# A change to a kernel

A Trainium2 kernel in raw Bass. Each change is traced through the code before it is run; then its result is given, and at the end why.

## The inputs

From the reference program:

~~~python
kernel_name = 'mk_conv_seq_d2_conv_nchw256_r4_32205c'
_drawn_inputs = setup_inputs
def setup_inputs(seed: int=0):
    np.random.seed(seed)
    _w = jnp.asarray
    def _rec_inputs():
        import jax
        import jax.numpy as jnp
        _gk = jax.random.key(seed)
        x = -0.000125 + 0.9999 * jax.random.normal(jax.random.fold_in(_gk, 1), (8, 64, 32, 32), jnp.float32)
        return x
    x = _rec_inputs()
    def _L0_conv_setup():
        import jax, jax.numpy as jnp
        import numpy as np
        HEADS = 8
        DIM_HEAD = 32
        EPS = 1e-05
        key = jax.random.key(seed)
        ks = jax.random.split(key, 4)
        dim = 64
        hidden = HEADS * DIM_HEAD
        x = jax.random.normal(ks[0], (8, dim, 32, 32), dtype=jnp.float32)
        g = jnp.ones((1, dim, 1, 1), jnp.float32)
        b = jnp.zeros((1, dim, 1, 1), jnp.float32)
        w_qkv = jax.random.normal(ks[1], (3 * hidden, dim), dtype=jnp.float32) * dim ** (-0.5)
        w_out = jax.random.normal(ks[2], (dim, hidden), dtype=jnp.float32) * hidden ** (-0.5)
        b_out = jnp.zeros((dim,), jnp.float32)
        return {'x': x, 'g': g, 'b': b, 'w_qkv': w_qkv, 'w_out': w_out, 'b_out': b_out}
    _L0_conv_all = _L0_conv_setup()
    _L0_conv_in = {k: v for k, v in _L0_conv_all.items() if k in ('g', 'b', 'w_qkv', 'w_out', 'b_out')}
    del _L0_conv_all
    def _L1_conv_setup():
        import jax, jax.numpy as jnp
        import numpy as np
        from jax import lax
        BN_EPS = 1e-05
        key = jax.random.key(seed)
        k1, k2 = jax.random.split(key)
        B, C, H, Wd = (32, 64, 56, 56)
        x = jax.random.normal(k1, (B, C, H, Wd), dtype=jnp.float32)
        W = jax.random.normal(k2, (C, C, 3, 3), dtype=jnp.float32) * 0.05
        gamma = jnp.ones((C,), dtype=jnp.float32)
        beta = jnp.zeros((C,), dtype=jnp.float32)
        return {'x': x, 'W': W, 'gamma': gamma, 'beta': beta}
    _L1_conv_all = _L1_conv_setup()
    _L1_conv_in = {k: v for k, v in _L1_conv_all.items() if k in ('W', 'gamma', 'beta')}
    del _L1_conv_all
    return {'x': x, 'L0_conv_g': _L0_conv_in['g'], 'L0_conv_b': _L0_conv_in['b'], 'L0_conv_w_qkv': _L0_conv_in['w_qkv'], 'L0_conv_w_out': _L0_conv_in['w_out'], 'L0_conv_b_out': _L0_conv_in['b_out'], 'L1_conv_W': _L1_conv_in['W'], 'L1_conv_gamma': _L1_conv_in['gamma'], 'L1_conv_beta': _L1_conv_in['beta']}
def setup_inputs(seed=0):
    import zlib
    import numpy as np
    out = dict(_drawn_inputs(seed))
    spreads = {'L0_conv_g': (1.0, 0.2),
     'L0_conv_b': (0.0, 0.1),
     'L0_conv_b_out': (0.0, 0.1),
     'L1_conv_gamma': (1.0, 0.2),
     'L1_conv_beta': (0.0, 0.1)}
    factors = {}
    for name, (base, spread) in spreads.items():
        noise = np.random.default_rng([zlib.crc32(name.encode()), seed]).standard_normal(out[name].shape)
        drawn = base * np.exp(spread * noise) if base else spread * noise
        out[name] = jnp.asarray(drawn.astype(out[name].dtype))
    for name, factor in factors.items():
        out[name] = (out[name] * factor).astype(out[name].dtype)
    return out
~~~

## The kernel

This version passes the check below.

~~~python
import concourse.bass as bass
from concourse import mybir
from contextlib import ExitStack
def attention_then_binary_conv(nc, x, ln_g, ln_b, w_qkv, w_out, b_out, conv_w, bn_gamma, bn_beta, out):
    f32, bf16, f16 = mybir.dt.float32, mybir.dt.bfloat16, mybir.dt.float16
    ALU, ACT, AX = mybir.AluOpType, mybir.ActivationFunctionType, mybir.AxisListType
    B, C, H, W = x.shape
    P = 128
    N = H * W
    HID = w_out.shape[1]
    DH = 32
    HEADS = HID // DH
    NT = HID // P
    HPT = P // DH
    PAIRS = B // 2
    BANK = 512
    HALVES = N // BANK
    UNITS = PAIRS * HALVES
    CH = N // P
    CPB = CH // HALVES
    TAPS = conv_w.shape[2] * conv_w.shape[3]
    ROWS = H // HALVES
    SCALE = float(DH) ** -0.5
    LN_EPS = BN_EPS = 1e-5
    LAST = B - 1
    WARM = 7
    x_d = x.rearrange("(q b) c h w -> q (b c) (h w)", b=2)
    out_d = out.rearrange("(q b) c h w -> q (b c) (h w)", b=2)
    w_d = w_qkv.rearrange("(k t p) i -> k p t i", k=3, p=P)
    with ExitStack() as ctx:
        def sb(name, shape, dt=f32):
            return ctx.enter_context(nc.sbuf_tensor(name, shape, dt))
        def sem(name):
            return ctx.enter_context(nc.semaphore(name))
        ident = sb("ident", [P, P])
        ident_bf = sb("ident_bf", [P, P], bf16)
        mean_mat = sb("mean_mat", [P, P])
        center_mat = sb("center_mat", [P, P])
        fold = sb("fold", [P, 2, C])
        unfold = sb("unfold", [P, P])
        eps = sb("eps", [P, 1])
        wk_in = sb("wk_in", [P, NT, 2, C])
        wq_in = sb("wq_in", [P, NT, 2, C])
        wv_in = sb("wv_in", [P, NT, 2, C])
        wo_in = sb("wo_in", [C, HID])
        wc_in = sb("wc_in", [C, C * TAPS])
        vec_rows = sb("vec_rows", [5, 2, C])
        vec = sb("vec", [P, 6])
        G_, B_, BO_, GA_, BE_, BS_ = range(6)
        wk_hi = sb("wk_hi", [P, NT, P], bf16)
        wk_lo = sb("wk_lo", [P, NT, P], bf16)
        wo_heads = sb("wo_heads", [P, NT, HPT, C])
        u_all = sb("u_all", [P, HEADS, C])
        wc_sign = sb("wc_sign", [C, TAPS, 2, C], bf16)
        wc_t = sb("wc_t", [P, 2, 6, C], bf16)
        X = sb("X", [P, PAIRS, N])
        XN = sb("XN", [P, PAIRS, N])
        sq = sb("sq", [P, 2, BANK])
        lnv = sb("lnv", [P, 2, BANK])
        rstd = sb("rstd", [P, 2, BANK])
        x_hi = sb("x_hi", [P, 2, N], bf16)
        x_lo = sb("x_lo", [P, 2, N], bf16)
        S = sb("S", [P, B, N], bf16)
        XT = sb("XT", [P, B, CH, 2, C], bf16)
        E = sb("E", [P, NT, N])
        et_hi = sb("et_hi", [P, NT, N], bf16)
        et_lo = sb("et_lo", [P, NT, N], bf16)
        negmax = sb("negmax", [P, NT])
        Z = sb("Z", [P, B, NT])
        rz = sb("rz", [P, NT])
        PT = sb("PT", [P, NT, P])
        R = sb("R", [P, NT, C])
        MM = sb("MM", [P, B, 2, C], bf16)
        SG = sb("SG", [P, B, H + 2, W + 2], bf16)
        Y = sb("Y", [P, PAIRS, N], f16)
        ST = sb("ST", [P, PAIRS, HALVES, 6])
        MV = sb("MV", [P, 2])
        FS = sb("FS", [P, 3])
        tiny = sb("tiny", [P, 6])
        T4 = sb("T4", [P, 4, BANK])
        ps = ctx.enter_context(nc.psum_tensor("ps", [P, 8, BANK], f32))
        def banks(a, n=2):
            return ps[:, a:a + n, :].rearrange("p a n -> p (a n)")
        pc = [ps[:, n, :] for n in range(4)]
        pv = [ps[:, 4, :], ps[:, 5, :]]
        xt_ps = [ps[:, 6, :].bitcast(bf16), ps[:, 7, :].bitcast(bf16)]
        k_ps = [banks(0), banks(2)]
        t_ps = [ps[:, 4, :], ps[:, 5, :]]
        d_ps = ps[:, 6, 0:NT * P]
        r_ps = ps[:, 7, 0:NT * C]
        m_ps = ps[:, 7, 256:256 + P]
        f_ps = [banks(0), banks(2)]
        c_ps = [banks(4), banks(6)]
        two = range(2)
        x_loaded = [sem(f"x_loaded{n}") for n in range(PAIRS + 1)]
        wk_loaded, wo_loaded, wc_loaded = sem("wk_loaded"), sem("wo_loaded"), sem("wc_loaded")
        wv_loaded, wq_loaded = sem("wv_loaded"), sem("wq_loaded")
        vec_loaded, vec_ready = sem("vec_loaded"), sem("vec_ready")
        zeroed, ident_ready, mats_ready = sem("zeroed"), sem("ident_ready"), sem("mats_ready")
        dve_const = sem("dve_const")
        wkt_done, wot_done, ct_done, u_done = sem("wkt_done"), sem("wot_done"), sem("ct_done"), sem("u_done")
        wkh_ready, wkl_ready, heads_ready, u_ready, wct_ready = (
            sem("wkh_ready"), sem("wkl_ready"), sem("heads_ready"), sem("u_ready"), sem("wct_ready"))
        wsign_ready = sem("wsign_ready")
        centered, squared, var_done, lnv_ready, rstd_ready = (
            sem("centered"), sem("squared"), sem("var_done"), sem("lnv_ready"), sem("rstd_ready"))
        scaled, hi_ready, lo_ready, xt_done = sem("scaled"), sem("hi_ready"), sem("lo_ready"), sem("xt_done")
        stacked = [sem(f"stacked{q}") for q in range(PAIRS)]
        xt_kept = [sem(f"xt_kept{s}") for s in two]
        k_ready = [sem(f"k_ready{t}") for t in two]
        max_ready = [sem(f"max_ready{t}") for t in two]
        exp_ready = [sem(f"exp_ready{t}") for t in two]
        et_done = [sem(f"et_done{h}") for h in two]
        eth_ready = [sem(f"eth_ready{h}") for h in two]
        etl_ready = [sem(f"etl_ready{h}") for h in two]
        d_done = [sem(f"d_done{t}") for t in two]
        pt_ready, r_done, rz_ready, r_ready, m_done, mm_ready = (
            sem("pt_ready"), sem("r_done"), sem("rz_ready"), sem("r_ready"), sem("m_done"), sem("mm_ready"))
        f_done = [sem(f"f_done{s}") for s in two]
        x1_ready = sem("x1_ready")
        sg_ready = sem("sg_ready")
        conv_done = [sem(f"conv_done{s}") for s in two]
        y_ready = sem("y_ready")
        st_ready = sem("st_ready")
        mv_ready, fold_done, bn_step, bn_act, affine_ready = (
            sem("mv_ready"), sem("fold_done"), sem("bn_step"), sem("bn_act"), sem("affine_ready"))
        t4_ready = sem("t4_ready")
        o_ready = sem("o_ready")
        stored = sem("stored")
        sg_zeroed = sem("sg_zeroed")
        shifted = [sem(f"shifted{q}") for q in range(PAIRS)]
        block = ctx.enter_context(nc.Block())
        @block.sync
        def _(sp):
            for h in range(HALVES):
                sp.dma_start(X[:, 0, h * BANK:(h + 1) * BANK], x_d[0, :, h * BANK:(h + 1) * BANK]
                             ).then_inc(x_loaded[h], 16)
            for q in range(1, PAIRS):
                sp.dma_start(X[:, q, :], x_d[q]).then_inc(x_loaded[q + 1], 16)
            for q in range(PAIRS):
                sp.wait_ge(hi_ready, 2 * q + 2)
                sp.dma_start(S[0:C, q * 2, :], x_hi[0:C, q % 2, :]).then_inc(stacked[q], 16)
                sp.dma_start(S[C:P, q * 2 + 1, :], x_hi[C:P, q % 2, :]).then_inc(stacked[q], 16)
                sp.wait_ge(lo_ready, 2 * q + 2)
                sp.dma_start(S[C:P, q * 2, :], x_lo[0:C, q % 2, :]).then_inc(stacked[q], 16)
                sp.dma_start(S[0:C, q * 2 + 1, :], x_lo[C:P, q % 2, :]).then_inc(stacked[q], 16)
            for q in range(PAIRS):
                sp.wait_ge(sg_ready, 2 * q + 2)
                sp.dma_start(SG[C:P, 2 * q, 0:H + 1, :], SG[0:C, 2 * q, 1:H + 2, :]).then_inc(shifted[q], 16)
                sp.dma_start(SG[0:C, 2 * q + 1, 0:H + 1, :], SG[C:P, 2 * q + 1, 1:H + 2, :]).then_inc(shifted[q], 16)
            for n in range(PAIRS * HALVES):
                q, h = n // HALVES, n % HALVES
                sp.wait_ge(o_ready, n + 1)
                sp.dma_start(out_d[q, :, h * BANK:(h + 1) * BANK], XN[:, q, h * BANK:(h + 1) * BANK]
                             ).then_inc(stored, 16)
            sp.wait_ge(stored, 16 * PAIRS * HALVES)
        @block.gpsimd
        def _(pool):
            nc.gpsimd.memset(ident[:], 0.0).then_inc(zeroed, 1)
            pool.wait_ge(zeroed, 1)
            nc.gpsimd.affine_select(out=ident[:], in_=ident[:], compare_op=ALU.not_equal, fill=1.0, base=0,
                                    pattern=[[-1, P]], channel_multiplier=1).then_inc(ident_ready, 1)
            for d in two:
                pool.dma_start(wk_in[:, :, d, :], w_d[1]).then_inc(wk_loaded, 16)
            pool.dma_start(wo_in[:], w_out).then_inc(wo_loaded, 16)
            nc.gpsimd.memset(wo_heads[:], 0.0).then_inc(zeroed, 1)
            for d in two:
                pool.dma_start(wv_in[:, :, d, :], w_d[2]).then_inc(wv_loaded, 16)
            pool.dma_start(wc_in[:], conv_w.rearrange("o i h w -> o (i h w)")).then_inc(wc_loaded, 16)
            nc.gpsimd.memset(wc_t[:], 0.0).then_inc(zeroed, 1)
            for d in two:
                pool.dma_start(wq_in[:, :, d, :], w_d[0]).then_inc(wq_loaded, 16)
            nc.gpsimd.memset(SG[:], 0.0).then_inc(sg_zeroed, 1)
        @block.scalar
        def _(act):
            nc.scalar.preload_act_table_set("natural_log_exp_and_others")
            for i, v in enumerate((ln_g.rearrange("a c h w -> a (c h w)"), ln_b.rearrange("a c h w -> a (c h w)"),
                                   b_out.unsqueeze(0), bn_gamma.unsqueeze(0), bn_beta.unsqueeze(0))):
                act.dma_start(vec_rows[i:i + 1], v.unsqueeze(1).broadcast_to([1, 2, C])).then_inc(vec_loaded, 16)
            def square(n):
                act.wait_ge(centered, n + 1)
                if n >= 2:
                    act.wait_ge(var_done, n - 1)
                nc.scalar.activation(sq[:, n % 2, :], pc[n % 4], ACT.Square).then_inc(squared, 1)
            def inverse_std(n):
                act.wait_ge(var_done, n + 1)
                nc.scalar.activation(lnv[:, n % 2, :], pv[n % 2], ACT.Ln, bias=eps[:, 0:1]).then_inc(lnv_ready, 1)
                act.wait_ge(lnv_ready, n + 1)
                if n >= 2:
                    act.wait_ge(scaled, n - 1)
                nc.scalar.activation(rstd[:, n % 2, :], lnv[:, n % 2, :], ACT.Exp, scale=-0.5).then_inc(rstd_ready, 1)
            def keep_xt(n):
                q, h = n // HALVES, n % HALVES
                act.wait_ge(xt_done, n + 1)
                nc.scalar.copy(XT[:, 2 * q:2 * q + 2, h * CPB:(h + 1) * CPB].rearrange("p b k e c -> p (k e) b c"),
                               xt_ps[n % 2].rearrange("p (k b c) -> p k b c", b=2, c=C)).then_inc(xt_kept[0], 1)
            act.wait_ge(dve_const, 1)
            square(0)
            square(1)
            inverse_std(0)
            act.wait_ge(wkt_done, 1)
            nc.scalar.copy(wk_hi[:].rearrange("p t c -> p (t c)"), ps[:, 6, 0:NT * P]).then_inc(wkh_ready, 1)
            for n in range(UNITS):
                if n > 0:
                    inverse_std(n)
                if n + 2 < UNITS:
                    square(n + 2)
                if n == 0:
                    act.wait_ge(wc_loaded, 16)
                    for d in two:
                        nc.scalar.activation(wc_sign[:, :, d, :].rearrange("o t i -> o i t"),
                                             wc_in[:].rearrange("o (i t) -> o i t", t=TAPS), ACT.Sign
                                             ).then_inc(wsign_ready, 1)
                if n >= 2 and n % 2 == 0:
                    keep_xt(n - 2)
            def exp(b, t):
                act.wait_ge(max_ready[t], b + 1)
                if not isinstance(b, int) or b:
                    act.wait_ge(et_done[1], b * 2 + t - 1)
                nc.scalar.activation(E[:, t, :], k_ps[t], ACT.Exp, bias=negmax[:, t:t + 1],
                                     accum_out=Z[:, bass.ds(b, 1), t]).then_inc(exp_ready[t], 1)
            def split_hi(b, t):
                for h in two:
                    act.wait_ge(et_done[h], b * 2 + t + 1)
                    act.wait_ge(d_done[t], b)
                    nc.scalar.copy(et_hi[:, t, h * BANK:(h + 1) * BANK], t_ps[h]).then_inc(eth_ready[h], 1)
            def keep_pt(b):
                act.wait_ge(d_done[1], b + 1)
                act.wait_ge(r_done, b)
                nc.scalar.copy(PT[:].rearrange("p t c -> p (t c)"), d_ps).then_inc(pt_ready, 1)
            def act_step(b, first=False, last=False):
                split_hi(b, 0)
                exp(b, 1)
                if not first:
                    keep_pt(b - 1)
                split_hi(b, 1)
                if not last:
                    exp(b + 1, 0)
            exp(0, 0)
            keep_xt(UNITS - 2)
            act_step(0, first=True)
            act_step(1)
            with act.Fori(2, LAST) as b:
                act_step(b)
            act_step(LAST, last=True)
            def signs(q):
                act.wait_ge(sg_zeroed, 1)
                act.wait_ge(x1_ready, q + 1)
                for d in two:
                    half = slice(d * C, d * C + C)
                    nc.scalar.activation(SG[half, 2 * q + d, 1:H + 1, 1:W + 1],
                                         X[half, q, :].rearrange("p (h w) -> p h w", h=H),
                                         ACT.Sign).then_inc(sg_ready, 1)
            def keep_y(q):
                act.wait_ge(conv_done[q % 2], q // 2 + 1)
                nc.scalar.copy(Y[:, q, :], c_ps[q % 2]).then_inc(y_ready, 1)
            keep_pt(LAST)
            signs(0)
            signs(1)
            signs(2)
            keep_y(0)
            signs(3)
            keep_y(1)
            keep_y(2)
            keep_y(3)
            act.wait_ge(bn_step, 2)
            nc.scalar.activation(tiny[:, 1:2], tiny[:, 0:1], ACT.Ln, bias=eps[:, 0:1]).then_inc(bn_act, 1)
            act.wait_ge(bn_act, 1)
            nc.scalar.activation(tiny[:, 2:3], tiny[:, 1:2], ACT.Exp, scale=-0.5).then_inc(bn_act, 1)
            act.wait_ge(affine_ready, 1)
            for n in range(PAIRS * HALVES):
                q, h = n // HALVES, n % HALVES
                if n >= 4:
                    act.wait_ge(o_ready, n - 3)
                nc.scalar.activation(T4[:, n % 4, :], Y[:, q, h * BANK:(h + 1) * BANK], ACT.Identity,
                                     bias=tiny[:, 5:6], scale=tiny[:, 3:4]).then_inc(t4_ready, 1)
        @block.vector
        def _(dve):
            nc.vector.memset(mean_mat[:], 0.0).then_inc(mats_ready, 1)
            nc.vector.memset(eps[:], LN_EPS).then_inc(dve_const, 1)
            dve.wait_ge(mats_ready, 1)
            for d in two:
                nc.vector.memset(mean_mat[d * C:d * C + C, d * C:d * C + C], 1.0 / C).then_inc(mats_ready, 1)
            dve.wait_ge(ident_ready, 1)
            dve.wait_ge(mats_ready, 3)
            nc.vector.tensor_tensor(center_mat[:], ident[:], mean_mat[:], ALU.subtract).then_inc(mats_ready, 1)
            nc.vector.tensor_copy(ident_bf[:], ident[:]).then_inc(dve_const, 1)
            nc.vector.tensor_tensor(unfold[:, 0:C], ident[:, 0:C], ident[:, C:P], ALU.add).then_inc(dve_const, 1)
            dve.wait_ge(dve_const, 3)
            for d in two:
                nc.vector.tensor_scalar(fold[:, d, :], unfold[:, 0:C], 0.5, None, ALU.mult).then_inc(dve_const, 1)
            dve.wait_ge(dve_const, 5)
            nc.vector.tensor_tensor(unfold[:], ident[:], fold[:].rearrange("p d c -> p (d c)"),
                                    ALU.subtract).then_inc(dve_const, 1)
            def normalise(n):
                q, h = n // HALVES, n % HALVES
                part = slice(h * BANK, (h + 1) * BANK)
                dve.wait_ge(rstd_ready, n + 1)
                nc.vector.scalar_tensor_tensor(XN[:, q, part], pc[n % 4], vec[:, G_:G_ + 1], rstd[:, n % 2, :],
                                               op0=ALU.mult, op1=ALU.mult).then_inc(scaled, 1)
                dve.wait_ge(scaled, n + 1)
                if n >= 4:
                    dve.wait_ge(xt_done, n - 3)
                    dve.wait_ge(stacked[q - 2], 64)
                nc.vector.tensor_scalar(x_hi[:, q % 2, part], XN[:, q, part], vec[:, B_:B_ + 1], None, ALU.add
                                        ).then_inc(hi_ready, 1)
                dve.wait_ge(hi_ready, n + 1)
                nc.vector.scalar_tensor_tensor(x_lo[:, q % 2, part], XN[:, q, part], vec[:, B_:B_ + 1],
                                               x_hi[:, q % 2, part], op0=ALU.add, op1=ALU.subtract
                                               ).then_inc(lo_ready, 1)
            def keep_xt(n):
                q, h = n // HALVES, n % HALVES
                dve.wait_ge(xt_done, n + 1)
                nc.vector.tensor_copy(XT[:, 2 * q:2 * q + 2, h * CPB:(h + 1) * CPB]
                                      .rearrange("p b k e c -> p (k e) b c"),
                                      xt_ps[n % 2].rearrange("p (k b c) -> p k b c", b=2, c=C)
                                      ).then_inc(xt_kept[1], 1)
            dve.wait_ge(wkh_ready, 1)
            nc.vector.tensor_copy(vec[:, 0:5], ps[:, 6, NT * P:NT * P + 5]).then_inc(vec_ready, 1)
            nc.vector.tensor_tensor(wk_lo[:].rearrange("p t c -> p (t c)"), ps[:, 6, 0:NT * P],
                                    wk_hi[:].rearrange("p t c -> p (t c)"), ALU.subtract).then_inc(wkl_ready, 1)
            dve.wait_ge(vec_ready, 1)
            nc.vector.tensor_tensor(vec[:, BS_:BS_ + 1], vec[:, B_:B_ + 1], vec[:, BO_:BO_ + 1], ALU.add
                                    ).then_inc(vec_ready, 1)
            dve.wait_ge(wot_done, 1)
            dve.wait_ge(zeroed, 3)
            for g in range(HPT):
                rows = slice(g * DH, (g + 1) * DH)
                nc.vector.tensor_copy(wo_heads[rows, :, g, :],
                                      ps[rows, 7, 0:NT * C].rearrange("p (t c) -> p t c", c=C)
                                      ).then_inc(heads_ready, 1)
            for n in range(UNITS):
                normalise(n)
                if n == 0:
                    dve.wait_ge(u_done, 1)
                    nc.vector.tensor_scalar(u_all[:].rearrange("p h c -> p (h c)"), ps[:, 7, :], SCALE, None,
                                            ALU.mult).then_inc(u_ready, 1)
                if n == 1:
                    dve.wait_ge(ct_done, 1)
                    taps = xt_ps[0][:, 0:TAPS * C].rearrange("p (r k c) -> p r k c", r=3, c=C)
                    for d in two:
                        own, ahead = slice(d * C, d * C + C), slice(C - d * C, P - d * C)
                        nc.vector.tensor_copy(wc_t[own, d, 0:3, :], taps[own, 0]).then_inc(wct_ready, 1)
                        nc.vector.tensor_copy(wc_t[ahead, d, 0:3, :], taps[ahead, 1]).then_inc(wct_ready, 1)
                        nc.vector.tensor_copy(wc_t[ahead, d, 3:6, :], taps[ahead, 2]).then_inc(wct_ready, 1)
                if n >= 3 and n % 2:
                    keep_xt(n - 2)
            def row_max(b, t):
                dve.wait_ge(k_ready[t], b + 1)
                nc.vector.tensor_reduce(negmax[:, t:t + 1], k_ps[t], AX.X, ALU.max, negate=True
                                        ).then_inc(max_ready[t], 1)
            def split_lo(b, t):
                for h in two:
                    dve.wait_ge(eth_ready[h], b * 2 + t + 1)
                    dve.wait_ge(d_done[t], b)
                    nc.vector.tensor_tensor(et_lo[:, t, h * BANK:(h + 1) * BANK], t_ps[h],
                                            et_hi[:, t, h * BANK:(h + 1) * BANK], ALU.subtract
                                            ).then_inc(etl_ready[h], 1)
            def divide_r(b):
                dve.wait_ge(exp_ready[1], b + 1)
                dve.wait_ge(exp_ready[0], b + 1)
                nc.vector.reciprocal(rz[:], Z[:, bass.ds(b, 1), :].rearrange("p b t -> p (b t)")).then_inc(rz_ready, 1)
                dve.wait_ge(rz_ready, b + 1)
                dve.wait_ge(r_done, b + 1)
                dve.wait_ge(m_done, b)
                for t in range(NT):
                    nc.vector.tensor_scalar(R[:, t, :], r_ps[:, t * C:(t + 1) * C], rz[:, t:t + 1], None,
                                            ALU.mult).then_inc(r_ready, 1)
            def split_m(b):
                dve.wait_ge(m_done, b + 1)
                hi, lo = (MM[:, bass.ds(b, 1), e, :].rearrange("p b c -> p (b c)") for e in two)
                nc.vector.tensor_scalar(hi, m_ps[:, 0:C], 1.0, None, ALU.mult).then_inc(mm_ready, 1)
                dve.wait_ge(mm_ready, b * 2 + 1)
                nc.vector.tensor_tensor(lo, m_ps[:, 0:C], hi, ALU.subtract).then_inc(mm_ready, 1)
            def dve_step(b, prev=True, pprev=True, last=False):
                row_max(b, 1)
                if pprev:
                    split_m(b - 2)
                split_lo(b, 0)
                if not last:
                    row_max(b + 1, 0)
                split_lo(b, 1)
                if prev:
                    divide_r(b - 1)
            row_max(0, 0)
            keep_xt(UNITS - 1)
            dve_step(0, prev=False, pprev=False)
            dve_step(1, pprev=False)
            with dve.Fori(2, LAST) as b:
                dve_step(b)
            def add_input(q):
                dve.wait_ge(f_done[q % 2], q // 2 + 1)
                nc.vector.scalar_tensor_tensor(X[:, q, :], f_ps[q % 2], vec[:, BS_:BS_ + 1], XN[:, q, :],
                                               op0=ALU.add, op1=ALU.add).then_inc(x1_ready, 1)
            def statistics(q):
                dve.wait_ge(y_ready, q + 1)
                for h in range(HALVES):
                    nc.vector.bn_stats(ST[:, q, h, :], Y[:, q, h * BANK:(h + 1) * BANK]).then_inc(st_ready, 1)
            dve_step(LAST, last=True)
            add_input(0)
            split_m(LAST - 1)
            add_input(1)
            divide_r(LAST)
            add_input(2)
            split_m(LAST)
            add_input(3)
            for q in range(PAIRS):
                statistics(q)
            dve.wait_ge(st_ready, PAIRS * HALVES)
            nc.vector.bn_aggr(MV[:], ST[:].rearrange("p q h e -> p (q h e)")).then_inc(mv_ready, 1)
            dve.wait_ge(fold_done, 1)
            nc.vector.tensor_copy(FS[:], ps[:, 0, 0:3]).then_inc(bn_step, 1)
            dve.wait_ge(bn_step, 1)
            nc.vector.scalar_tensor_tensor(tiny[:, 0:1], FS[:, 2:3], FS[:, 2:3], FS[:, 1:2], op0=ALU.mult,
                                           op1=ALU.add).then_inc(bn_step, 1)
            dve.wait_ge(bn_act, 2)
            nc.vector.tensor_tensor(tiny[:, 3:4], tiny[:, 2:3], vec[:, GA_:GA_ + 1], ALU.mult).then_inc(bn_step, 1)
            dve.wait_ge(bn_step, 3)
            nc.vector.tensor_tensor(tiny[:, 4:5], FS[:, 0:1], tiny[:, 3:4], ALU.mult).then_inc(bn_step, 1)
            dve.wait_ge(bn_step, 4)
            nc.vector.tensor_tensor(tiny[:, 5:6], vec[:, BE_:BE_ + 1], tiny[:, 4:5], ALU.subtract
                                    ).then_inc(affine_ready, 1)
            for n in range(PAIRS * HALVES):
                q, h = n // HALVES, n % HALVES
                part = slice(h * BANK, (h + 1) * BANK)
                dve.wait_ge(t4_ready, n + 1)
                nc.vector.tensor_tensor(XN[:, q, part], T4[:, n % 4, :], X[:, q, part], ALU.add).then_inc(o_ready, 1)
        @block.tensor
        def _(pe):
            def center(n):
                q, h = n // HALVES, n % HALVES
                pe.wait_ge(x_loaded[n if q == 0 else q + 1], 16)
                if n >= 4:
                    pe.wait_ge(scaled, n - 3)
                nc.tensor.matmul(pc[n % 4], center_mat[:], X[:, q, h * BANK:(h + 1) * BANK], start=True, stop=True
                                 ).then_inc(centered, 1)
            def variance(n):
                pe.wait_ge(squared, n + 1)
                if n >= 2:
                    pe.wait_ge(lnv_ready, n - 1)
                nc.tensor.matmul(pv[n % 2], mean_mat[:], sq[:, n % 2, :], start=True, stop=True
                                 ).then_inc(var_done, 1)
            def transpose_x(n):
                q, h = n // HALVES, n % HALVES
                pe.wait_ge(lo_ready, n + 1)
                if n >= 2:
                    pe.wait_ge(xt_kept[n % 2], n // 2)
                for k in range(CPB):
                    for e, src in enumerate((x_hi, x_lo)):
                        last = nc.tensor.transpose(xt_ps[n % 2][:, (2 * k + e) * P:(2 * k + e + 1) * P],
                                                   src[:, q % 2, (h * CPB + k) * P:(h * CPB + k + 1) * P],
                                                   ident_bf[:])
                last.then_inc(xt_done, 1)
            pe.wait_ge(mats_ready, 3)
            for _ in range(WARM):
                nc.tensor.matmul(ps[:, 7, 0:P], mean_mat[:], mean_mat[:], start=True, stop=True)
            pe.wait_ge(mats_ready, 4)
            center(0)
            center(1)
            variance(0)
            pe.wait_ge(vec_loaded, 80)
            nc.tensor.transpose(ps[:, 6, NT * P:NT * P + 5], vec_rows[:].rearrange("v d c -> v (d c)"),
                                ident[0:5, 0:5])
            pe.wait_ge(wk_loaded, 32)
            for t in range(NT):
                last = nc.tensor.transpose(ps[:, 6, t * P:(t + 1) * P], wk_in[:, t].rearrange("p d i -> p (d i)"),
                                           ident[:])
            last.then_inc(wkt_done, 1)
            center(2)
            pe.wait_ge(wo_loaded, 16)
            for t in range(NT):
                last = nc.tensor.transpose(ps[:, 7, t * C:(t + 1) * C], wo_in[:, t * P:(t + 1) * P], ident[0:C, 0:C])
            last.then_inc(wot_done, 1)
            for n in range(UNITS):
                if n > 0:
                    variance(n)
                if n + 3 < UNITS:
                    center(n + 3)
                if n == 0:
                    pe.wait_ge(wv_loaded, 32)
                    pe.wait_ge(heads_ready, HPT)
                    for t in range(NT):
                        last = nc.tensor.matmul(ps[:, 7, t * HPT * C:(t + 1) * HPT * C],
                                                wv_in[:, t].rearrange("p d i -> p (d i)"),
                                                wo_heads[:, t].rearrange("p h c -> p (h c)"), start=True, stop=True)
                    last.then_inc(u_done, 1)
                if n == 1:
                    pe.wait_ge(wsign_ready, 2)
                    pe.wait_ge(dve_const, 2)
                    pe.wait_ge(wkl_ready, 1)
                    for k in range(TAPS):
                        last = nc.tensor.transpose(xt_ps[0][:, k * C:(k + 1) * C],
                                                   wc_sign[:, k].rearrange("o d i -> o (d i)"), ident_bf[0:C, 0:C])
                    last.then_inc(ct_done, 1)
                if n == 2:
                    pe.wait_ge(wct_ready, 6)
                    pe.wait_ge(u_ready, 1)
                if n >= 2:
                    transpose_x(n - 2)
            def keys(b, t):
                pe.wait_ge(exp_ready[t], b)
                for w, first in ((wk_hi, True), (wk_lo, False)):
                    for h in two:
                        last = nc.tensor.matmul(k_ps[t][:, h * BANK:(h + 1) * BANK], w[:, t, :],
                                                S[:, bass.ds(b, 1), h * BANK:(h + 1) * BANK]
                                                .rearrange("p b n -> p (b n)"), start=first, stop=not first)
                last.then_inc(k_ready[t], 1)
            def transpose_e(b, t):
                pe.wait_ge(exp_ready[t], b + 1)
                for h in two:
                    pe.wait_ge(etl_ready[h], b * 2 + t)
                    for k in range(CPB):
                        last = nc.tensor.transpose(t_ps[h][:, k * P:(k + 1) * P],
                                                   E[:, t, (h * CPB + k) * P:(h * CPB + k + 1) * P], ident[:])
                    last.then_inc(et_done[h], 1)
            def context(b, t):
                if t == 0:
                    pe.wait_ge(pt_ready, b)
                for h in two:
                    pe.wait_ge(etl_ready[h], b * 2 + t + 1)
                    for k in range(h * CPB, (h + 1) * CPB):
                        for e in (et_hi, et_lo):
                            last = nc.tensor.matmul(d_ps[:, t * P:(t + 1) * P],
                                                    XT[:, bass.ds(b, 1), k].rearrange("p b d c -> p (b d c)"),
                                                    e[:, t, k * P:(k + 1) * P],
                                                    start=(k == 0 and e is et_hi), stop=(k == CH - 1 and e is et_lo))
                last.then_inc(d_done[t], 1)
            def project(b):
                pe.wait_ge(pt_ready, b + 1)
                pe.wait_ge(mm_ready, b * 2)
                for h in range(HEADS):
                    t, g = h // HPT, h % HPT
                    last = nc.tensor.matmul(r_ps[g * DH:(g + 1) * DH, t * C:(t + 1) * C],
                                            PT[:, t, g * DH:(g + 1) * DH], u_all[:, h, :], start=True, stop=True)
                last.then_inc(r_done, 1)
            def matrix(b):
                pe.wait_ge(r_ready, b * 2 + 2)
                for t in range(NT):
                    last = nc.tensor.matmul(m_ps, wq_in[:, t].rearrange("p d i -> p (d i)"),
                                            R[:, t:t + 1, :].broadcast_to([P, 2, C]), start=(t == 0),
                                            stop=(t == NT - 1))
                last.then_inc(m_done, 1)
            def pe_step(b, prev=True, pprev=True, last=False):
                transpose_e(b, 0)
                if pprev:
                    matrix(b - 2)
                if prev:
                    context(b - 1, 1)
                if not last:
                    keys(b + 1, 0)
                transpose_e(b, 1)
                if prev:
                    project(b - 1)
                context(b, 0)
                if not last:
                    keys(b + 1, 1)
            pe.wait_ge(wkl_ready, 1)
            pe.wait_ge(stacked[0], 64)
            pe.wait_ge(scaled, UNITS - 2)
            keys(0, 0)
            transpose_x(UNITS - 2)
            pe.wait_ge(scaled, UNITS)
            keys(0, 1)
            transpose_x(UNITS - 1)
            pe.wait_ge(wq_loaded, 32)
            pe.wait_ge(lnv_ready, UNITS)
            for s in two:
                pe.wait_ge(xt_kept[s], UNITS // 2)
            pe_step(0, prev=False, pprev=False)
            for q in range(1, PAIRS):
                pe.wait_ge(stacked[q], 64)
            pe_step(1, pprev=False)
            with pe.Fori(2, LAST) as b:
                pe_step(b)
            def apply_matrix(q):
                pe.wait_ge(mm_ready, 4 * q + 4)
                pe.wait_ge(x1_ready, max(q - 1, 0))
                for h in range(HALVES):
                    for e in two:
                        for d in two:
                            last = nc.tensor.matmul(f_ps[q % 2][d * C:d * C + C, h * BANK:(h + 1) * BANK],
                                                    MM[:, 2 * q + d, e, :],
                                                    S[:, 2 * q + d, h * BANK:(h + 1) * BANK],
                                                    start=(e == 0), stop=(e == 1))
                last.then_inc(f_done[q % 2], 1)
            def convolve(q):
                pe.wait_ge(shifted[q], 32)
                pe.wait_ge(sg_ready, 2 * q + 2)
                pe.wait_ge(y_ready, max(q - 1, 0))
                for h in range(HALVES):
                    for k in range(6):
                        r, c = h * ROWS + k // 3, k % 3
                        for d in two:
                            last = nc.tensor.matmul(c_ps[q % 2][d * C:d * C + C, h * BANK:(h + 1) * BANK],
                                                    wc_t[:, d, k, :], SG[:, 2 * q + d, r:r + ROWS, c:c + W],
                                                    start=(k == 0), stop=(k == 5))
                last.then_inc(conv_done[q % 2], 1)
            pe_step(LAST, last=True)
            pe.wait_ge(exp_ready[0], B)
            apply_matrix(0)
            context(LAST, 1)
            matrix(LAST - 1)
            pe.wait_ge(exp_ready[1], B)
            apply_matrix(1)
            project(LAST)
            apply_matrix(2)
            for h in two:
                pe.wait_ge(etl_ready[h], B * NT)
            convolve(0)
            matrix(LAST)
            apply_matrix(3)
            pe.wait_ge(pt_ready, B)
            pe.wait_ge(mm_ready, 2 * B)
            convolve(1)
            convolve(2)
            convolve(3)
            pe.wait_ge(mv_ready, 1)
            nc.tensor.matmul(ps[:, 0, 0:2], fold[:].rearrange("p d c -> p (d c)"), MV[:], start=True, stop=True)
            nc.tensor.matmul(ps[:, 0, 2:3], unfold[:], MV[:, 0:1], start=True, stop=True).then_inc(fold_done, 1)
_INS = ["x", "L0_conv_g", "L0_conv_b", "L0_conv_w_qkv", "L0_conv_w_out", "L0_conv_b_out", "L1_conv_W",
        "L1_conv_gamma", "L1_conv_beta"]
def kernel(**inputs):
    import numpy as _np
    import concourse.bacc as _bacc
    from concourse import mybir as _mybir
    from concourse.bass_utils import run_bass_kernel_spmd as _run
    nc = _bacc.Bacc("TRN2", target_bir_lowering=False, num_devices=1)
    arrays, args = {}, []
    for name in _INS:
        a = _np.ascontiguousarray(inputs[name])
        arrays[f"in_{name}"] = a
        args.append(nc.dram_tensor(f"in_{name}", a.shape, _mybir.dt.from_np(a.dtype), kind="ExternalInput").ap())
    shape = _np.shape(inputs["x"])
    out = nc.dram_tensor("out_0", shape, _mybir.dt.float32, kind="ExternalOutput").ap()
    attention_then_binary_conv(nc, *args, out)
    r = _run(nc, [arrays], core_ids=[0])
    return r.results[0]["out_0"]
~~~

## The check

Each version is built for the chip and then run in the instruction-level simulator with its race detector on. The run must end, and the outputs must be finite and agree with the reference within bounds. A version can fail by a data race, a semaphore race, a deadlock, NaN or inf, wrong values, a read of memory that it has not written, or a refusal by the build. The simulator fills memory that was never written with NaN and refuses most reads of bytes that still belong to an earlier tile.

## Change 1, to the kernel above

~~~diff
--- before.py
+++ after.py
@@ -173,10 +173,10 @@
             nc.gpsimd.memset(SG[:], 0.0).then_inc(sg_zeroed, 1)
         @block.scalar
         def _(act):
-            nc.scalar.preload_act_table_set("natural_log_exp_and_others")
             for i, v in enumerate((ln_g.rearrange("a c h w -> a (c h w)"), ln_b.rearrange("a c h w -> a (c h w)"),
                                    b_out.unsqueeze(0), bn_gamma.unsqueeze(0), bn_beta.unsqueeze(0))):
                 act.dma_start(vec_rows[i:i + 1], v.unsqueeze(1).broadcast_to([1, 2, C])).then_inc(vec_loaded, 16)
+            nc.scalar.preload_act_table_set("natural_log_exp_and_others")
             def square(n):
                 act.wait_ge(centered, n + 1)
                 if n >= 2:
@@ -193,11 +193,17 @@
                 q, h = n // HALVES, n % HALVES
                 act.wait_ge(xt_done, n + 1)
                 nc.scalar.copy(XT[:, 2 * q:2 * q + 2, h * CPB:(h + 1) * CPB].rearrange("p b k e c -> p (k e) b c"),
-                               xt_ps[n % 2].rearrange("p (k b c) -> p k b c", b=2, c=C)).then_inc(xt_kept[0], 1)
+                               xt_ps[n % 2].rearrange("p (k b c) -> p k b c", b=2, c=C)).then_inc(xt_kept[n % 2], 1)
             act.wait_ge(dve_const, 1)
             square(0)
             square(1)
             inverse_std(0)
+            act.wait_ge(wot_done, 1)
+            act.wait_ge(zeroed, 2)
+            for g in range(HPT):
+                rows = slice(g * DH, (g + 1) * DH)
+                nc.scalar.copy(wo_heads[rows, :, g, :], ps[rows, 7, 0:NT * C].rearrange("p (t c) -> p t c", c=C)
+                               ).then_inc(heads_ready, 1)
             act.wait_ge(wkt_done, 1)
             nc.scalar.copy(wk_hi[:].rearrange("p t c -> p (t c)"), ps[:, 6, 0:NT * P]).then_inc(wkh_ready, 1)
             for n in range(UNITS):
@@ -211,8 +217,13 @@
                         nc.scalar.activation(wc_sign[:, :, d, :].rearrange("o t i -> o i t"),
                                              wc_in[:].rearrange("o (i t) -> o i t", t=TAPS), ACT.Sign
                                              ).then_inc(wsign_ready, 1)
+                if n == 1:
+                    act.wait_ge(u_done, 1)
+                    nc.scalar.activation(u_all[:].rearrange("p h c -> p (h c)"), ps[:, 7, :], ACT.Copy, scale=SCALE
+                                         ).then_inc(u_ready, 1)
                 if n >= 2 and n % 2 == 0:
                     keep_xt(n - 2)
+            keep_xt(UNITS - 3)
             def exp(b, t):
                 act.wait_ge(max_ready[t], b + 1)
                 if not isinstance(b, int) or b:
@@ -238,6 +249,7 @@
                     exp(b + 1, 0)
             exp(0, 0)
             keep_xt(UNITS - 2)
+            keep_xt(UNITS - 1)
             act_step(0, first=True)
             act_step(1)
             with act.Fori(2, LAST) as b:
@@ -315,6 +327,10 @@
                                       .rearrange("p b k e c -> p (k e) b c"),
                                       xt_ps[n % 2].rearrange("p (k b c) -> p k b c", b=2, c=C)
                                       ).then_inc(xt_kept[1], 1)
+            def row_max(b, t):
+                dve.wait_ge(k_ready[t], b + 1)
+                nc.vector.tensor_reduce(negmax[:, t:t + 1], k_ps[t], AX.X, ALU.max, negate=True
+                                        ).then_inc(max_ready[t], 1)
             dve.wait_ge(wkh_ready, 1)
             nc.vector.tensor_copy(vec[:, 0:5], ps[:, 6, NT * P:NT * P + 5]).then_inc(vec_ready, 1)
             nc.vector.tensor_tensor(wk_lo[:].rearrange("p t c -> p (t c)"), ps[:, 6, 0:NT * P],
@@ -322,19 +338,8 @@
             dve.wait_ge(vec_ready, 1)
             nc.vector.tensor_tensor(vec[:, BS_:BS_ + 1], vec[:, B_:B_ + 1], vec[:, BO_:BO_ + 1], ALU.add
                                     ).then_inc(vec_ready, 1)
-            dve.wait_ge(wot_done, 1)
-            dve.wait_ge(zeroed, 3)
-            for g in range(HPT):
-                rows = slice(g * DH, (g + 1) * DH)
-                nc.vector.tensor_copy(wo_heads[rows, :, g, :],
-                                      ps[rows, 7, 0:NT * C].rearrange("p (t c) -> p t c", c=C)
-                                      ).then_inc(heads_ready, 1)
             for n in range(UNITS):
                 normalise(n)
-                if n == 0:
-                    dve.wait_ge(u_done, 1)
-                    nc.vector.tensor_scalar(u_all[:].rearrange("p h c -> p (h c)"), ps[:, 7, :], SCALE, None,
-                                            ALU.mult).then_inc(u_ready, 1)
                 if n == 1:
                     dve.wait_ge(ct_done, 1)
                     taps = xt_ps[0][:, 0:TAPS * C].rearrange("p (r k c) -> p r k c", r=3, c=C)
@@ -343,12 +348,10 @@
                         nc.vector.tensor_copy(wc_t[own, d, 0:3, :], taps[own, 0]).then_inc(wct_ready, 1)
                         nc.vector.tensor_copy(wc_t[ahead, d, 0:3, :], taps[ahead, 1]).then_inc(wct_ready, 1)
                         nc.vector.tensor_copy(wc_t[ahead, d, 3:6, :], taps[ahead, 2]).then_inc(wct_ready, 1)
-                if n >= 3 and n % 2:
+                if n >= 3 and n % 2 and n < UNITS - 1:
                     keep_xt(n - 2)
-            def row_max(b, t):
-                dve.wait_ge(k_ready[t], b + 1)
-                nc.vector.tensor_reduce(negmax[:, t:t + 1], k_ps[t], AX.X, ALU.max, negate=True
-                                        ).then_inc(max_ready[t], 1)
+                if n == UNITS - 2:
+                    row_max(0, 0)
             def split_lo(b, t):
                 for h in two:
                     dve.wait_ge(eth_ready[h], b * 2 + t + 1)
@@ -382,8 +385,6 @@
                 split_lo(b, 1)
                 if prev:
                     divide_r(b - 1)
-            row_max(0, 0)
-            keep_xt(UNITS - 1)
             dve_step(0, prev=False, pprev=False)
             dve_step(1, pprev=False)
             with dve.Fori(2, LAST) as b:
@@ -451,12 +452,24 @@
                                                    src[:, q % 2, (h * CPB + k) * P:(h * CPB + k + 1) * P],
                                                    ident_bf[:])
                 last.then_inc(xt_done, 1)
+            def keys(b, t):
+                pe.wait_ge(exp_ready[t], b)
+                for w, first in ((wk_hi, True), (wk_lo, False)):
+                    for h in two:
+                        last = nc.tensor.matmul(k_ps[t][:, h * BANK:(h + 1) * BANK], w[:, t, :],
+                                                S[:, bass.ds(b, 1), h * BANK:(h + 1) * BANK]
+                                                .rearrange("p b n -> p (b n)"), start=first, stop=not first)
+                last.then_inc(k_ready[t], 1)
             pe.wait_ge(mats_ready, 3)
             for _ in range(WARM):
                 nc.tensor.matmul(ps[:, 7, 0:P], mean_mat[:], mean_mat[:], start=True, stop=True)
             pe.wait_ge(mats_ready, 4)
             center(0)
             center(1)
+            pe.wait_ge(wo_loaded, 16)
+            for t in range(NT):
+                last = nc.tensor.transpose(ps[:, 7, t * C:(t + 1) * C], wo_in[:, t * P:(t + 1) * P], ident[0:C, 0:C])
+            last.then_inc(wot_done, 1)
             variance(0)
             pe.wait_ge(vec_loaded, 80)
             nc.tensor.transpose(ps[:, 6, NT * P:NT * P + 5], vec_rows[:].rearrange("v d c -> v (d c)"),
@@ -467,10 +480,6 @@
                                            ident[:])
             last.then_inc(wkt_done, 1)
             center(2)
-            pe.wait_ge(wo_loaded, 16)
-            for t in range(NT):
-                last = nc.tensor.transpose(ps[:, 7, t * C:(t + 1) * C], wo_in[:, t * P:(t + 1) * P], ident[0:C, 0:C])
-            last.then_inc(wot_done, 1)
             for n in range(UNITS):
                 if n > 0:
                     variance(n)
@@ -495,16 +504,13 @@
                 if n == 2:
                     pe.wait_ge(wct_ready, 6)
                     pe.wait_ge(u_ready, 1)
+                if n == UNITS - 1:
+                    pe.wait_ge(wkl_ready, 1)
+                    pe.wait_ge(stacked[0], 64)
+                    pe.wait_ge(scaled, UNITS - 2)
+                    keys(0, 0)
                 if n >= 2:
                     transpose_x(n - 2)
-            def keys(b, t):
-                pe.wait_ge(exp_ready[t], b)
-                for w, first in ((wk_hi, True), (wk_lo, False)):
-                    for h in two:
-                        last = nc.tensor.matmul(k_ps[t][:, h * BANK:(h + 1) * BANK], w[:, t, :],
-                                                S[:, bass.ds(b, 1), h * BANK:(h + 1) * BANK]
-                                                .rearrange("p b n -> p (b n)"), start=first, stop=not first)
-                last.then_inc(k_ready[t], 1)
             def transpose_e(b, t):
                 pe.wait_ge(exp_ready[t], b + 1)
                 for h in two:
@@ -554,10 +560,6 @@
                 context(b, 0)
                 if not last:
                     keys(b + 1, 1)
-            pe.wait_ge(wkl_ready, 1)
-            pe.wait_ge(stacked[0], 64)
-            pe.wait_ge(scaled, UNITS - 2)
-            keys(0, 0)
             transpose_x(UNITS - 2)
             pe.wait_ge(scaled, UNITS)
             keys(0, 1)
~~~

### Trace

1. Hunks in order.
- ACT: the table preload moves below five `vec_rows` DMAs.
- ACT `keep_xt` increments `xt_kept[n % 2]` instead of `xt_kept[0]`.
- ACT gains the `wo_heads` copies (bank 7, `heads_ready`) behind `wot_done` 1 and `zeroed` 2.
- ACT gains `u_all` (bank 7, `u_done`, `u_ready`) at n == 1, then `keep_xt(5)` and `keep_xt(7)`.
- DVE: `row_max` is defined earlier. The `wo_heads` block goes, with its waits `wot_done` 1 and `zeroed` 3. The `u_all` block goes, with its `u_done` wait. `keep_xt(5)` and `keep_xt(7)` go. `row_max(0, 0)` moves to after `normalise(6)`.
- PE: `keys` is defined earlier. The `wo_in` transposes (bank 7) move ahead of `variance(0)`. `keys(0, 0)` (banks 0, 1) moves into n == 7, before `transpose_x(5)`.

Constants: UNITS 8, PAIRS 4, HALVES 2, NT 2, HPT 4, CPB 4, C 64, TAPS 9.

2. Preload. The DMAs write `vec_rows` and read DRAM; the preload touches neither. The first table function is `square(0)`, still after the preload.

3. `xt_kept` counts. ACT keeps 0, 2, 4 in its loop (n = 2, 4, 6), then 5, 6, 7. DVE keeps `n - 2` for n = 3 and 5, so 1 and 3; n = 7 is cut by `n < UNITS - 1`. Each unit is kept once. `xt_kept[0]` gets 0, 2, 4, 6 and ends at 4. `xt_kept[1]` gets DVE 1, DVE 3, ACT 5, ACT 7 and ends at 4.

Can two engines' increments on `xt_kept[1]` stand in for one another? `transpose_x(5)` waits for 2. ACT's keep of 5 waits `xt_done` 6, which follows `transpose_x(5)`, so only the two DVE increments can meet it. `transpose_x(7)` waits for 3, and ACT's keep of 7 waits `xt_done` 8, so it cannot contribute. The final wait for 4 needs all four. No ambiguity.

4. `wo_heads` on ACT. PE's seven warm matmuls and the transposes share bank 7 on one engine, and matmuls complete in program order. `last.then_inc(wot_done, 1)` precedes ACT's reads. The source is `ps[rows, 7, 0:128]` fp32 with rows starting at 0, 32, 64, 96; ScalarE may read PSUM and write SBUF. PE's next write to bank 7 is the u matmul, behind `pe.wait_ge(heads_ready, HPT)`, four increments from four copies.

Is the memset of `wo_heads` finished first? Pool's increments of `zeroed` are `ident` = 1, `wo_heads` = 2, `wc_t` = 3. `act.wait_ge(zeroed, 2)` covers `wo_heads` exactly.

Start-up cycle? ACT runs squares 0 and 1, then `inverse_std(0)` needing `var_done` 1. PE runs centers 0 and 1, waits for `wo_loaded` (a DMA), transposes, then `variance(0)`, then the wk transposes. Nothing there waits for ACT's copies. PE meets `heads_ready` only in n = 0, and ACT reaches the copies without it. No cycle.

5. The removed DVE block carried `dve.wait_ge(zeroed, 3)`. Three covered the `wc_t` memset as well as `wo_heads`. Who else needs the third? DVE at n == 1 writes `wc_t[own, d, 0:3, :]`, `wc_t[ahead, d, 0:3, :]` and `wc_t[ahead, d, 3:6, :]`. Pool writes the whole of the same buffer in `nc.gpsimd.memset(wc_t[:], 0.0).then_inc(zeroed, 1)`. The new ACT wait stops at 2, and no other line waits `zeroed` for 3.

6. Is there an indirect order from that memset to the DVE copies? DVE's waits up to that point:
- `ident_ready`: Pool work before the memset.
- `mats_ready`, `dve_const`: DVE's own.
- `wkh_ready`: ACT, after `wkt_done` and the wait for `zeroed` 2.
- `rstd_ready`, `scaled`, `hi_ready`, `vec_ready`: ACT, PE and DVE work on x and vectors.
- `ct_done`: PE, after `wsign_ready` 2, `dve_const` 2, `wkl_ready` 1.

`wsign_ready` comes from ACT after `act.wait_ge(wc_loaded, 16)`. That DMA is issued by Pool on the line before the `wc_t` memset, so its completion says nothing about the memset. `wv_loaded` is issued earlier still. `wq_loaded` is issued after the memset, but PE first waits for it past the unit loop. `sg_zeroed` is waited on only in `signs`. No chain reaches the memset's completion.

7. What the overlap means. Pool and DVE have separate instruction streams, synchronised only through semaphores, as the architecture overview of the Trainium skill states. A late memset would erase the taps; an early one is harmless. Timing may well put the memset first, as `ct_done` comes far into the start, but no semaphore enforces it. PE's reads of `wc_t` in `convolve` follow `wct_ready` 6, and are likewise not ordered after the memset by any `zeroed` wait. This is a write-write pair on `wc_t` with nothing between, present on every schedule as a missing order.

8. `u_all` on ACT. At ACT n == 1, `inverse_std(1)` needs `var_done` 2, from PE n = 1; then `square(3)`, then `u_done`, set in PE n = 0. PE waits for `u_ready` in n = 2. PE's ct transposes in n = 1 go to bank 6 while ACT reads bank 7, so no bank is shared. `scale=SCALE` is an immediate with a Copy function. `transpose_x(1)`, the next writer of bank 7, follows `u_ready`. Sound.

9. `keys(0, 0)` inside n == 7. It overwrites banks 0 and 1, which held centers 4 and 5. `scaled` 6 covers `normalise(4)` and `normalise(5)`; `variance(7)` waited `squared` 8, covering ACT's reads. DVE may then read bank 2 in `normalise(6)`, a different bank. `stacked[0]` 64 covers all four DMAs into S for batches 0 and 1.

10. Does DVE's early `row_max(0, 0)` close a cycle? It waits for `k_ready[0]` 1 after `normalise(6)`. PE before that point needs `lo_ready` 5, `xt_kept[0]` 2 (ACT keep 2 at n = 4), `squared` 8 (ACT n = 5), `lnv_ready` 6 and `scaled` 6. None needs `normalise(7)`. Next, `transpose_x(5)` needs `lo_ready` 6 and `xt_kept[1]` 2, the latter from DVE n = 5. ACT's `keep_xt(5)` then gets `xt_done` 6, `exp(0, 0)` gets `max_ready[0]`, and keeps 6 and 7 follow `transpose_x(6)` and `transpose_x(7)`. `normalise(7)` needs `rstd_ready` 8, from ACT's n = 7, itself fed by `variance(7)` ahead of `keys(0, 0)`. It all advances.

11. Step 0 of attention: PE waits for `lnv_ready` 8 and both `xt_kept` at 4 before reusing banks 4 to 7, and those counts are reachable by step 3.

12. Weighing. The rearranged pipeline holds and should not hang. The one fault is the lost `zeroed` 3 wait: Pool's `wc_t` memset and DVE's tap copies are unordered. With the race detector on, that is expected as a data race even if the values would come out right.

Verdict before the run: it fails with a data race (chance of passing: 4 in 100).

### Result

The version failed with a data race.

~~~text
RaceCondition: Single-core race (core 0)
WRITE(wc_t) without proper synchronization with prior op WRITE(wc_t) which is Pool instruction #15, but this WRITE is only synchronized with Pool instructions through #11.
Prior Instruction I-124 :  PL Memset out=[dt.bfloat16@wc_t_set:[[768, 128], [1, 768]]] mode=Const constant=0  update:S[zeroed]++1
Current Instruction I-411 : DVE TensorCopy wait:S[ct_done]>=1 out=[dt.bfloat16@wc_t_set:[[768, 64], [1, 192]]] in=[dt.bfloat16@ps_set+6144:[[8192, 64], [1, 192]]]  update:S[wct_ready]++1
~~~

## Trying a fix

Step 5 found this: Pool #15 is the `wc_t` memset, DVE I-411 the first tap copy; Pool is known only through #11, consistent with `zeroed` 2. DVE needs `zeroed` 3 before its copies; `wct_ready` then carries that order to PE.

~~~diff
--- before.py
+++ after.py
@@ -343,4 +343,5 @@
                 if n == 1:
                     dve.wait_ge(ct_done, 1)
+                    dve.wait_ge(zeroed, 3)
                     taps = xt_ps[0][:, 0:TAPS * C].rearrange("p (r k c) -> p r k c", r=3, c=C)
                     for d in two:
~~~

The third increment of `zeroed` belongs to the `wc_t` memset, so all six DVE tap copies now follow it, and PE's reads follow through `wct_ready`. Pool's stream up to that memset waits only for its own first increment, so no cycle forms. ACT's wait for 2 stays enough for `wo_heads`. The remaining risk is a second fault in the later moved lines, such as `keys(0, 0)` or the shared `xt_kept[1]`, whose counts appear sound. Chance of passing: 91 in 100.

The patched version passed the check.

The pass confirms that the missing order was the only fault the check met; the moved lines passed together, none tested alone, and the patched version was not run on a chip. The added wait cures the fault and keeps the whole change. It gives up only the overlap of the `wc_t` memset with the tap copies, which was the fault itself. Raising ACT's `act.wait_ge(zeroed, 2)` to 3 would also order the copies, through `wkh_ready`, but would hold `wo_heads` back for a memset it does not need.

## Why change 1 failed

Engines run in parallel and only semaphores order them, as the architecture page of the Trainium skill states; a wait for a count protects every write counted up to it when one engine's compute instructions make all the increments, as Pool's memsets do on `zeroed`. In the kernel before the change, `dve.wait_ge(zeroed, 3)` stood earlier in the DVE stream, in the `wo_heads` block, and so protected the taps too.

A chip has the same missing order: a memset landing late would zero taps and spoil the convolution. Whether the timing ever allows it is not run.

The trace in hindsight. Step 5 decided it by listing what the removed `zeroed` wait had covered. Step 6 then closed the indirect paths, including `wc_loaded`, whose DMA is issued before the memset, and `wq_loaded`, waited on too late.

Step 7's remark that timing may well put the memset first is a guess; the report names only the missing order. Its remark on PE's reads of `wc_t` holds for `zeroed` alone: `convolve` also waits for `sg_ready`, which ACT raises after `sg_zeroed`, and Pool runs that memset after the one of `wc_t`.

To carry over. When a wait leaves an engine's stream, alone or with a block that moves to another engine, list every buffer that the removed wait count covered, and find for each later read or write that relied on it, on the old engine or behind that engine's own semaphores, what still orders it after the access that the count stood for.
